# A change to a kernel

A Trainium2 kernel in raw Bass. Each change is traced through the code before it is run; then its result is given, and at the end why.

## The inputs

From the reference program:

~~~python
kernel_name = 'mk_early_fusion_d1_tok_img512_r4_da2f59'
~~~

The reference program's inputs, by name, type and shape:

~~~text
x: float32 [128, 3, 196, 196]
txt: float32 [128, 128, 128]
L0_tok_W: float32 [128, 588]
L0_tok_b: float32 [128]
L0_tok_token: float32 [1, 128]
L0_tok_pos: float32 [197, 128]
L0_attn_Wk: float32 [128, 32]
L0_attn_bk: float32 [32]
L0_attn_Wq: float32 [128, 32]
L0_attn_bq: float32 [32]
L0_attn_Wv: float32 [128, 128]
L0_attn_bv: float32 [128]
L0_attn_set_weights: float32 [4]
L0_attn_pos_freqs: float32 [8]
L0_attn_Wg: float32 [128, 128]
L0_attn_bg: float32 [128]
L0_attn_pos_weight: float32 [1]
L0_attn_Wo: float32 [128, 128]
L0_attn_bo: float32 [128]
L0_ffn_gate_w: float32 [64, 128]
L0_ffn_w1: float32 [64, 128, 64]
L0_ffn_w3: float32 [64, 128, 64]
L0_ffn_w2: float32 [64, 64, 128]
L0_ffn_sw1: float32 [128, 128]
L0_ffn_sw3: float32 [128, 128]
L0_ffn_sw2: float32 [128, 128]
~~~

## The kernel

This version passes the check below. Parts that the changes do not touch are left out, as marked.

~~~python
from contextlib import ExitStack
import numpy as np
import concourse.bass as bass
from concourse import mybir
F32 = mybir.dt.float32
BF16 = mybir.dt.bfloat16
I32 = mybir.dt.int32
U32 = mybir.dt.uint32
ALU = mybir.AluOpType
ACT = mybir.ActivationFunctionType
AX = mybir.AxisListType
B, C, H, G = 128, 3, 196, 14
P = H // G
D = 128
NIMG = G * G + 1
NTXT = 128
L = NIMG + NTXT
SETS, PLANES = 4, 8
HF = SETS * PLANES
E, TOPK, CAP, FH = 64, 2, 256, 64
PAIRS = B // 2
TILE = 128
TILES = [(0, TILE), (TILE, NIMG - TILE), (NIMG, NTXT)]
NT = len(TILES)
T1 = TILES[1][1]
CP = C * P
XW = P + G * H
COPIES = 3
SHIFT = 5
KROWS = COPIES * CP
W_COL, E_COL, P_COL, T_COL = D, D + 2, D + 4, D + 6
ROW = D + 7
SLOTS = E * CAP
TOKENS = B * L
SPARE = 4 * TILE
LN_EPS = 1e-5
ROUTE = 2.5
SIG_M1 = 1.0 / (1.0 + float(np.exp(1.0)))
PI_LOW = 3.1415925
TWO_PI = float(np.float32(2.0) * np.float32(np.pi))
# ... lines 41 to 43 left out
ROUND = 1.5 * 2.0**23
FAR = 1.0e6
CONST = {}
# ... lines 47 to 51 left out
CW = _at
def constants():
    t = np.zeros((128, CW), np.float32)
    def put(name, v):
        a, b = CONST[name]
        t[:, a:b] = v
# ... lines 58 to 80 left out
class Pair:
    def __init__(self, twice, j, c):
        self.twice, self.j, self.c = twice, j, c
    def back(self, n):
        return Pair(self.twice, self.j, self.c - n)
    @property
    def u(self):
        return self.c % 2
    def runs(self):
        return self.j is not None or 0 <= self.c < PAIRS
    def count(self):
        return self.c + 1 if self.j is None else self.twice + (self.c + 1)
    def uses(self):
        return self.c // 2 + 1 if self.j is None else self.j + (self.c // 2 + 1)
    def number(self):
        return self.c if self.j is None else self.twice + self.c
def first(pair):
    return pair.j is None and pair.c == 0
SKEW = 3
AHEAD = 1
HEAD = 4
TAIL0 = PAIRS - 2 * AHEAD
def steps(eng, body):
    for k in range(-AHEAD, HEAD):
        body(Pair(None, None, k))
    with_loop = (TAIL0 - HEAD) // 2
    assert HEAD + 2 * with_loop == TAIL0 and HEAD % 2 == 0
    with eng.Fori(HEAD // 2, HEAD // 2 + with_loop) as j:
        twice = j * 2
        for u in range(2):
            body(Pair(twice, j, u))
    for k in range(TAIL0, PAIRS + SKEW):
        body(Pair(None, None, k))
def wait(eng, sem, pair, back=0):
    q = pair.back(back)
    if q.j is not None or 0 <= q.c < PAIRS:
        eng.wait_ge(sem, q.count())
def wait_dma(eng, sems, pair, each, back=0):
    q = pair.back(back)
    if q.j is not None or q.c >= 0:
        eng.wait_ge(sems[q.u], q.uses() * (16 * each))
class Experts:
    def __init__(self, j, m):
        self.j, self.m = j, m
    def number(self):
        return self.j * 4 + self.m
    def next(self):
        return Experts(self.j, self.m + 1)
    @property
    def u(self):
        return self.m % 2
    @property
    def load(self):
        return self.m % 4
    def fixed(self):
        return isinstance(self.j, int)
def expert_pairs(eng, body):
    turns = E // 8
    for m in range(4):
        body(Experts(0, m))
    with eng.Fori(1, turns - 1) as j:
        for m in range(4):
            body(Experts(j, m))
    for m in range(4):
        body(Experts(turns - 1, m))
def wait_expert(eng, sem, pair, back=0, each=1):
    n = pair.number() + (1 - back)
    if not pair.fixed() or n > 0:
        eng.wait_ge(sem, n * each)
def is_first(pair):
    return pair.fixed() and pair.number() == 0
def is_last(pair):
    return pair.fixed() and pair.number() == E // 2 - 1
def program(nc, t, out, slots_d):
    ctx = ExitStack()
    with ctx:
        def sb(name, shape, dt=F32):
            return ctx.enter_context(nc.sbuf_tensor(name, shape, dt))
        def sem(name):
            return ctx.enter_context(nc.semaphore(name))
        def sems(name):
            return [sem(f"{name}{u}") for u in range(2)]
        const = sb("const", [128, CW])
        def cst(name, p=128):
            a, b = CONST[name]
            return const[0:p, a:b]
        ident = cst("ident")
        w_tok = sb("w_tok", [KROWS, SHIFT, D])
        pos_raw = sb("pos_raw", [128, 2, D])
        tok_col = sb("tok_col", [D, 1])
        b_col = sb("b_col", [D, 1])
        pos_t = sb("pos_t", [D, NIMG])
# ... lines 173 to 191 left out
        setx = sb("setx", [128, 4 * SETS])
        wcol = sb("wcol", [128, 8])
        wn = sb("wn", [128, L])
        freq = sb("freq", [40, 1])
        feat = sb("feat", [40, L])
        pos_a = sb("pos_a", [128, 2 * L])
        half_pi = sb("half_pi", [128, 1])
        pw_col = sb("pw_col", [128, 1])
        neg_half = sb("neg_half", [128, 2 * NT])
        xin = sb("xin", [128, 2, 2, XW])
        h_t = sb("h_t", [D, 2, 2, 2 * TILE])
        h = sb("h", [128, 2, 2, NT, D])
        xh = sb("xh", [128, 2, 2 * NT, D])
        st1 = sb("st1", [128, 2, 2 * NT, 6])
        ms1 = sb("ms1", [128, 2, 2 * NT])
        dm1 = sb("dm1", [128, 2 * NT])
        m21 = sb("m21", [128, 2 * NT])
        dd1 = sb("dd1", [128, 2 * NT])
        vs1 = sb("vs1", [128, 2 * NT])
# ... lines 211 to 262 left out
        sinv = sb("sinv", [128, 2 * NT])
        sl = sb("sl", [D, 2, L])
        su = sb("su", [D, 2, L])
        fin = sb("fin", [128, 2, 2 * NT, D])
        flat_a = a_t[:, :, :, :, :].rearrange("p u s a l -> p (u s a l)")
        w_raw = flat_a[:, 0:CP * P].rearrange("p (a b) -> p a b", b=P)
        w_pad = flat_a[:, CP * P:CP * P + SHIFT * KROWS].rearrange("p (m k) -> p m k", k=KROWS)
        ph = x_t[0:40, :, :, :].rearrange("p u s l -> p (u s) l")
        init_rows = sb("init_rows", [128, 8, ROW])
        flat_x = xin[:, :, :, :].rearrange("p u s w -> p (u s w)")
        at = [0]
        def part(*shape):
            n = int(np.prod(shape))
            a = flat_x[:, at[0]:at[0] + n]
            at[0] += n
            names = "abcd"[:len(shape)]
            return a.rearrange(f"p ({' '.join(names)}) -> p {' '.join(names)}", **dict(zip(names, shape)))
        spare = sb("spare", [128, 3])
        rows = part(4, 4, ROW)
# ... lines 282 to 304 left out
        mate = part(4, 2, CAP)
        ysum = part(4, 2, D)
        bank = ctx.enter_context(nc.psum_tensor("bank", [128, 8, 512], F32))
        s_const, s_wload, s_init, s_small = sem("s_const"), sem("s_wload"), sem("s_init"), sem("s_small")
        s_zero = sem("s_zero")
        s_late, s_wtok = sem("s_late"), sem("s_wtok")
        s_pre_v, s_pre_a, s_pre_p, s_pre_pe = sem("s_pre_v"), sem("s_pre_a"), sem("s_pre_p"), sem("s_pre_pe")
        s_setup = sem("s_setup")
        s_xin, s_txt, s_store, s_scat = sems("s_xin"), sems("s_txt"), sems("s_store"), sems("s_scat")
        s_pad = sem("s_pad")
        names = """pe_toka pe_tok pe_th pe_tx pe_k pe_q pe_va pe_vb pe_ga pe_gb pe_sc pe_ta pe_pa pe_tb pe_pb pe_woa pe_wob
            pe_tx2a pe_tx2b pe_lgt pe_lg pe_ffa pe_ffb pe_pf pe_oa pe_ob
            v_ht v_st1 v_mm1 v_dd1 v_vs1 v_ve1 v_nb1 v_m3a v_m3b v_max v_ma v_mb v_imax v_idx v_hot v_both v_lohi v_rlo v_sgl v_sg
            v_ssum v_sinv v_meta v_fina v_finb v_da v_db v_ea v_eb v_tota v_totb v_cnt v_pick v_place v_over v_slotf v_sloti
            v_carry v_tok v_va v_vb v_qn v_h2a v_h2b v_st2 v_mm2 v_dd2 v_vs2 v_ve2 v_nb2
            a_x2ta a_x2tb a_h a_lgt a_lg a_sia a_sib a_small a_xh a_pa a_pb a_xta a_xtb a_thk a_thq a_ga a_gb a_abs a_sin a_x2
            p_rs1 p_hb p_rs2 p_go p_hbo""".split()
        S = {n: sem(n) for n in names}
        enames = """e_tr e_xt e_z e_silu e_g e_y0 e_sel e_wd e_wm e_w e_cur e_spare e_yv e_comb e_sum
            e_rows e_prep e_psum e_same e_pm e_place e_mate e_mt e_kept e_move e_tok""".split()
        X = {n: sem(n) for n in enames}
        e_load = [sem(f"e_load{i}") for i in range(4)]
        e_add = sem("e_add")
        block = ctx.enter_context(nc.Block())
        N_W = 6
        N_SMALL = 4
        N_LATE = 8 + 4 + 6 + 3
# ... lines 332 to 334 left out
        def _(sp):
            sp.dma_start(w_raw[:, :, :], t["L0_tok_W"].rearrange("h (a b) -> h a b", b=P)).then_inc(s_wload, 16)
            sp.dma_start(const[:, :], t["consts"]).then_inc(s_const, 16)
            sp.dma_start(pos_raw[:, 0, :], t["L0_tok_pos"][0:TILE, :]).then_inc(s_wload, 16)
            sp.dma_start(pos_raw[0:T1, 1, :], t["L0_tok_pos"][TILE:NIMG, :]).then_inc(s_wload, 16)
            sp.dma_start(tok_col[:, :], t["L0_tok_token"].rearrange("o h -> h o")).then_inc(s_wload, 16)
            sp.dma_start(b_col[:, :], t["L0_tok_b"].rearrange("(h o) -> h o", o=1)).then_inc(s_wload, 16)
            sp.dma_start(gate_raw[:, :], t["L0_ffn_gate_w"]).then_inc(s_wload, 16)
            def late_loads():
                for i in range(4):
                    sp.dma_start(bk_col[i * HF:(i + 1) * HF, :], colr("L0_attn_bk")).then_inc(s_late, 16)
                    sp.dma_start(bq_col[i * HF:(i + 1) * HF, :], colr("L0_attn_bq")).then_inc(s_late, 16)
                for i in range(2):
                    sp.dma_start(wk[:, i * HF:(i + 1) * HF], t["L0_attn_Wk"]).then_inc(s_late, 16)
                    sp.dma_start(wq[:, i * HF:(i + 1) * HF], t["L0_attn_Wq"]).then_inc(s_late, 16)
                for name, dst in (("L0_attn_Wv", wv), ("L0_attn_Wg", wg), ("L0_attn_Wo", wo), ("L0_ffn_sw1", sw1),
                                  ("L0_ffn_sw3", sw3), ("L0_ffn_sw2", sw2)):
                    sp.dma_start(dst[:, :], t[name]).then_inc(s_late, 16)
                sp.dma_start(bg_col[:, :], colr("L0_attn_bg")).then_inc(s_late, 16)
                sp.dma_start(bv_row[:, :], row("L0_attn_bv", D)).then_inc(s_late, 16)
                sp.dma_start(bo_row[:, :], row("L0_attn_bo", D)).then_inc(s_late, 16)
            def empty_slots(part):
                sp.wait_ge(s_pre_p, 3)
                init_v = slots_d.rearrange("(n i p) r -> n p i r", p=128, i=8)
                for n in range(part * SLOTS // (128 * 8 * 2), (part + 1) * SLOTS // (128 * 8 * 2)):
                    sp.dma_start(init_v[n], init_rows[:, :, :]).then_inc(s_init, 16)
                if part == 1:
                    sp.dma_start(out[TOKENS:TOKENS + SPARE, :].rearrange("(i p) d -> p i d", p=128), init_rows[:, 0:4, 0:D])\
                        .then_inc(s_init, 16)
            def load(q):
                n = q.number()
                for i in range(2):
                    img = t["x"][bass.ds(n * 2 + i, 1)] if q.j is not None else t["x"][2 * q.c + i:2 * q.c + i + 1]
                    for c in range(C):
                        src = img[:, c].rearrange("o (g r) w -> r (o g) w", r=P)
                        for o in range(COPIES):
                            p0 = o * CP + c * P
                            dst = xin[p0:p0 + P, q.u, i, P - o * SHIFT:XW - o * SHIFT].rearrange("r (g w) -> r g w", w=H)
                            sp.dma_start(dst, src).then_inc(s_xin[q.u], 16)
                txt = t["txt"][bass.ds(n * 2, 2)] if q.j is not None else t["txt"][2 * q.c:2 * q.c + 2]
                return txt
            def body(k):
                q = k.back(-AHEAD)
                if q.runs():
                    wait(sp, S["pe_tok"], q, 2)
                    txt = load(q)
                    wait(sp, S["a_xh"], q, 2)
                    wait(sp, S["p_hb"], q, 2)
                    sp.dma_start(h[:, q.u, :, 2, :], txt.rearrange("s p d -> p s d")).then_inc(s_txt[q.u], 16)
                if first(q):
                    late_loads()
                for part in range(2):
                    if first(k.back(part + 1)):
                        empty_slots(part)
                q = k.back(3)
                if q.runs():
                    wait(sp, S["v_fina"], q)
                    wait(sp, S["v_finb"], q)
                    n = q.number()
                    o = out[bass.ds(n * (2 * L), 2 * L), :] if q.j is not None else out[q.c * 2 * L:(q.c + 1) * 2 * L, :]
                    o = o.rearrange("(s l) d -> l s d", s=2)
                    f = fin[:, q.u, :, :].rearrange("p (s t) d -> p t s d", s=2)
                    for i, (t0, nt) in enumerate(TILES):
                        sp.dma_start(o[t0:t0 + nt], f[0:nt, i]).then_inc(s_store[q.u], 16)
            sp.wait_ge(s_pad, 1)
            steps(sp, body)
            for u in range(2):
                sp.wait_ge(s_scat[u], 16 * 4 * NT * (PAIRS // 2))
                sp.wait_ge(s_store[u], 16 * NT * (PAIRS // 2))
            rows_v = slots_d.rearrange("(a q p) r -> a p q r", p=128, q=4)
            w13_v = [t[n].rearrange("(a e) d h -> a d e h", e=2) for n in ("L0_ffn_w1", "L0_ffn_w3")]
            w2_v = t["L0_ffn_w2"].rearrange("(a e) h d -> a (e h) d", e=2)
            def fetch(q):
                n, b = q.number(), q.load
                wait_expert(sp, X["e_y0"], q, 4)
                wait_expert(sp, X["e_prep"], q, 4)
                one = lambda v: (v[n:n + 1] if q.fixed() else v[bass.ds(n, 1)])
                sp.dma_start(rows[:, b, :, :], one(rows_v).rearrange("o p q r -> (o p) q r")).then_inc(e_load[b], 16)
                for i in range(2):
                    sp.dma_start(w13[:, b, i, :].rearrange("p (e h) -> p e h", e=2),
                                 one(w13_v[i]).rearrange("o d e h -> (o d) e h")).then_inc(e_load[b], 16)
                sp.dma_start(w2[:, b, :], one(w2_v).rearrange("o k d -> (o k) d")).then_inc(e_load[b], 16)
            expert_pairs(sp, fetch)
        @block.gpsimd
        def _(pool):
# ... lines 420 to 428 left out
            def rstd(ve, rs, q, s_ve, s_rs):
                wait(pool, s_ve, q)
                g.tensor_tensor(out=rs[:, q.u], in0=ve[:, q.u], in1=neg_half[:, :], op=ALU.pow).then_inc(s_rs, 1)
            def scatter(q, s):
                for i, (t0, nt) in enumerate(TILES):
                    for r in range(TOPK):
                        g.indirect_dma_start(
                            out=slots_d, out_offset=bass.IndirectOffsetOnAxis(
                                ap=slot[0:nt, q.u, r, s * NT + i:s * NT + i + 1], axis=0),
                            in_=xs[0:nt, q.u, s * NT + i, :], in_offset=None, bounds_check=SLOTS - 1,
                            oob_is_err=False).then_inc(s_scat[q.u], 16)
            def body(k):
                if k.runs():
                    rstd(ve1, rs1, k, S["v_ve1"], S["p_rs1"])
                if k.back(3).runs():
                    wait(pool, S["v_sloti"], k, 3)
                    wait(pool, S["v_meta"], k, 3)
                    if first(k.back(3)):
                        pool.wait_ge(s_init, 16 * (SLOTS // 1024 + 1))
                    wait(pool, S["p_go"], k, 4)
                    g.tensor_tensor(out=spare[:, 2:3], in0=neg_half[:, 0:1], in1=neg_half[:, 1:2], op=ALU.add)\
                        .then_inc(S["p_go"], 1)
                    for s in range(2):
                        scatter(k.back(3), s)
                if k.back(1).runs():
                    rstd(ve2, rs2, k.back(1), S["v_ve2"], S["p_rs2"])
                if k.runs():
                    wait(pool, S["a_xh"], k)
                    wait(pool, S["p_hbo"], k, 1)
                    g.tensor_tensor(out=hb[:, :, :], in0=h[:, k.u].rearrange("p s t d -> p (s t) d"),
                                    in1=xh[:, k.u], op=ALU.add).then_inc(S["p_hb"], 1)
                    wait(pool, S["p_hb"], k)
                    wait(pool, S["v_h2b"], k, 2)
                    g.tensor_tensor(out=hbo[:, k.u], in0=hb[:, :, :],
                                    in1=bo_row[:, :].rearrange("p (o d) -> p o d", o=1).to_broadcast([128, 2 * NT, D]),
                                    op=ALU.add).then_inc(S["p_hbo"], 1)
            steps(pool, body)
            for u in range(2):
                pool.wait_ge(s_store[u], 16 * NT * (PAIRS // 2))
            last_row = pool.to_reg(TOKENS + SPARE - 1)
            def add(q):
                wait_expert(pool, X["e_yv"], q)
                wait_expert(pool, X["e_spare"], q, 1)
                wait_expert(pool, e_add, q, 1, 64)
                g.tensor_tensor(out=spare[:, 0:1], in0=neg_half[:, 0:1], in1=neg_half[:, 1:2], op=ALU.add)\
                    .then_inc(X["e_spare"], 1)
                for m in range(4):
                    src = ysum[:, q.load, m, :] if m < 2 else ye[:, q.load, m, :]
                    g.indirect_dma_start(
                        out=out, out_offset=bass.IndirectOffsetOnAxis(ap=etok[:, q.load, m:m + 1], axis=0),
                        in_=src, in_offset=None, bounds_check=last_row,
                        compute_op=ALU.add).then_inc(e_add, 16)
            expert_pairs(pool, add)
            pool.wait_ge(e_add, (E // 2) * 64)
        @block.scalar
        def _(act):
            a = nc.scalar
            act.wait_ge(s_pre_p, 1)
            for i in range(2):
                act.dma_start(freq[i * 32:i * 32 + PLANES, :], colr("L0_attn_pos_freqs")).then_inc(s_small, 16)
            act.dma_start(setw[:, :], row("L0_attn_set_weights", SETS)).then_inc(s_small, 16)
            act.dma_start(pw_col[:, :], row("L0_attn_pos_weight", 1)).then_inc(s_small, 16)
            act.wait_ge(s_pre_v, 2)
            a.activation(setx[:, SETS:2 * SETS], setx[:, 0:SETS], ACT.Exp, accum_out=wcol[:, 1:2]).then_inc(s_pre_a, 1)
            a.activation(wcol[:, 2:3], pw_col[:, :], ACT.Exp, scale=-1.0).then_inc(s_pre_a, 1)
            act.wait_ge(s_pre_v, 3)
            a.activation(feat[0:PLANES, :], ph[0:PLANES, 1, :], ACT.Sin)
            a.activation(feat[32:40, :], ph[32:40, 1, :], ACT.Sin).then_inc(s_pre_a, 1)
            act.wait_ge(s_setup, 1)
            def position_part(y, s, done, ready, used):
                wait(act, S[ready], y)
                wait(act, S[used], y, 1)
                a.activation(pos_o[:, s, :], bank[:, 1 if s == 0 else 3, 0:L], ACT.Copy).then_inc(S[done], 1)
            def body(k):
                y, z = k.back(1), k.back(2)
                if k.runs():
                    wait(act, S["pe_th"], k)
                    wait(act, S["p_hb"], k, 2)
                    wait(act, S["v_st1"], k, 2)
                    a.activation(h[:, k.u, :, 0:2, :], bank[:, 7, :].rearrange("p (s t d) -> p s t d", s=2, t=2),
                                 ACT.Copy).then_inc(S["a_h"], 1)
                if z.runs():
                    wait(act, S["v_nb2"], z)
                    wait_dma(act, s_scat, z, 4 * NT, 2)
                    wait(act, S["pe_tx2b"], z, 2)
                    for i in range(2 * NT):
                        ins = a.activation(xs[:, z.u, i, 0:D], h2[:, z.u, i, :], ACT.Identity,
                                           bias=nb2[:, z.u, i:i + 1], scale=rs2[:, z.u, i:i + 1])
                    ins.then_inc(S["a_x2"], 1)
                if y.runs():
                    position_part(y, 0, "a_pa", "pe_pa", "v_tota")
                if z.runs():
                    for s, (done, ready) in enumerate((("a_x2ta", "pe_tx2a"), ("a_x2tb", "pe_tx2b"))):
                        if s == 0:
                            wait(act, S["pe_lgt"], z, 1)
                            wait(act, S["pe_ffb"], z, 1)
                        wait(act, S[ready], z)
                        a.activation(x2_t[:, s, :], bank[:, 4 + s, 0:L], ACT.Copy).then_inc(S[done], 1)
                if y.runs():
                    position_part(y, 1, "a_pb", "pe_pb", "v_totb")
                if k.runs():
                    wait(act, S["v_nb1"], k)
                    wait(act, S["pe_tx"], k, 2)
                    for i in range(2 * NT):
                        ins = a.activation(xh[:, k.u, i, :], h[:, k.u, i // NT, i % NT, :], ACT.Identity,
                                           bias=nb1[:, k.u, i:i + 1], scale=rs1[:, k.u, i:i + 1])
                    ins.then_inc(S["a_xh"], 1)
                if z.runs():
                    wait(act, S["pe_lgt"], z)
                    wait(act, S["pe_lg"], z, 1)
                    a.activation(lg_t[:, :], bank[:, 4, 0:L], ACT.Copy).then_inc(S["a_lgt"], 1)
                if z.runs():
                    for s, (done, ready, used) in enumerate((("a_sia", "pe_ffa", "v_m3a"), ("a_sib", "pe_ffb", "v_m3b"))):
                        wait(act, S[ready], z)
                        wait(act, S[used], z, 1)
                        a.activation(sl[:, s, :], bank[:, 6 if s == 0 else 1, 0:L], ACT.Silu).then_inc(S[done], 1)
                    wait(act, S["pe_lg"], z)
                    wait(act, S["v_imax"], z, 1)
                    a.activation(lg[:, :, :].rearrange("p (s t) e -> p t s e", s=2),
                                 bank[:, 7, 0:2 * NT * E].rearrange("p (t s e) -> p t s e", s=2, e=E), ACT.Copy).then_inc(S["a_lg"], 1)
                if k.runs():
                    wait(act, S["pe_tx"], k)
                    wait(act, S["pe_gb"], k, 2)
                    for s, (b, done) in enumerate(((3, "a_xta"), (7, "a_xtb"))):
                        a.activation(x_t[:, k.u, s, :], bank[:, b, 0:L], ACT.Copy).then_inc(S[done], 1)
                    wait(act, S["a_abs"], k, 2)
                    wait(act, S["pe_k"], k)
                    a.activation(ph_t[:, k.u, 0, :], bank[:, 6, 0:L], ACT.Tanh, bias=bk_col[:, :]).then_inc(S["a_thk"], 1)
                    wait(act, S["pe_q"], k)
                    a.activation(ph_t[:, k.u, 1, :], bank[:, 0, 0:L], ACT.Tanh, bias=bq_col[:, :]).then_inc(S["a_thq"], 1)
                    wait(act, S["a_thk"], k)
                    wait(act, S["a_thq"], k)
                    wait(act, S["a_sin"], k, 2)
                    a.activation(ph_a[:, k.u, :, :], ph_t[:, k.u, :, :], ACT.Abs, bias=cst("delta")).then_inc(S["a_abs"], 1)
                    wait(act, S["v_ea"], k, 2)
# ... lines 564 to 579 left out
            def expert(q):
                wait_expert(act, X["e_tr"], q)
                wait_expert(act, X["e_z"], q, 2)
                a.activation(xe_t[:, q.u, :], bank[:, q.u, :], ACT.Copy).then_inc(X["e_xt"], 1)
                wait_expert(act, X["e_z"], q)
                wait_expert(act, X["e_g"], q, 2)
                a.activation(ae[:, q.u, :], bank[:, 2 + q.u, 0:CAP], ACT.Silu).then_inc(X["e_silu"], 1)
            expert_pairs(act, expert)
        @block.tensor
        def _(pe):
# ... lines 590 to 599 left out
            def position_products():
                pe.wait_ge(s_pre_a, 3)
                mm(bank[:, 2, 0:L], feat[:, 0:TILE], feat[:, :], start=True, stop=True)
                mm(bank[:, 3, 0:L - TILE], feat[:, TILE:2 * TILE], feat[:, TILE:L], start=True, stop=False,
                   skip_group_check=True)
                mm(bank[:, 3, L - TILE:L], feat[:, NIMG:L], feat[:, NIMG:L], start=False, stop=True,
                   skip_group_check=True).then_inc(s_pre_pe, 1)
                pe.wait_ge(s_setup, 1)
            def project(y, s, src, done, free):
                wait(pe, S[src], y)
                wait(pe, S[free], y, 1)
                for i, (t0, _) in enumerate(TILES):
                    ins = mm(bank[:, 4 + s, i * D:(i + 1) * D], tot[:, s, t0:t0 + TILE], wo[:, :],
                             start=True, stop=True)
                ins.then_inc(S[done], 1)
            def scores(y, i):
                t0 = TILES[i][0]
                for s in range(2):
                    r = slice(64 * s, 64 * s + 64)
                    dst = (bank[:, 2 + 2 * s, 0:L], bank[:, 3 + 2 * s, 0:L - TILE], bank[:, 3 + 2 * s, L - TILE:L])[i]
                    ins = mm(dst, kq[r, y.u, 0, t0:t0 + TILE], qn[r, y.u, t0:L], start=(i < 2), stop=(i != 1),
                             skip_group_check=True)
                return ins
            def position_out(y, s, done):
                for i, (t0, nt) in enumerate(TILES):
                    c0 = (0, L, L + L - TILE)[i]
                    ins = mm(bank[:, 2 * s + 1, t0:L], v[0:nt, y.u, s, i, :], pos_a[0:nt, c0:c0 + L - t0],
                             start=(i == 0), stop=(i == NT - 1))
                ins.then_inc(S[done], 1)
            def phase_out(y, s, ready, done):
                wait(pe, S[ready], y)
                for i, (t0, nt) in enumerate(TILES):
                    c0 = (0, L, L + L - TILE)[i]
                    ins = mm(bank[:, 2 * s, t0:L], v[0:nt, y.u, s, i, :],
                             a_t[0:nt, y.u, s].rearrange("p a l -> p (a l)")[:, c0:c0 + L - t0],
                             start=(i == 0), stop=(i == NT - 1))
                ins.then_inc(S[done], 1)
            def body(k):
                y, z, w = k.back(1), k.back(2), k.back(3)
                if k.runs():
                    wait_dma(pe, s_xin, k, 2 * C * COPIES)
                    if first(k):
                        pe.wait_ge(s_wtok, 1)
                    wait(pe, S["a_thq"], k, 1)
                    wait(pe, S["v_va"], k, 1)
                    for s, done in enumerate(("pe_toka", "pe_tok")):
                        for m in range(SHIFT):
                            r = slice(0, KROWS if m + (COPIES - 1) * SHIFT < P else KROWS - CP)
                            ins = mm(bank[:, s, 0:NIMG], w_tok[r, m, :], xin[r, k.u, s, m:m + P * (NIMG - 1) + 1:P],
                                     start=(m == 0), stop=(m == SHIFT - 1))
                        ins.then_inc(S[done], 1)
                if first(k):
                    position_products()
                if y.runs():
                    wait(pe, S["a_sin"], y)
                    wait(pe, S["v_qn"], y)
                    wait(pe, S["v_vb"], y)
                    wait(pe, S["a_ga"], y)
                    wait(pe, S["v_fina"], y, 2)
                    wait(pe, S["v_finb"], y, 2)
                    scores(y, 0)
                if k.runs():
                    wait(pe, S["v_ht"], k)
                    wait(pe, S["a_gb"], k, 1)
                    for s in range(2):
                        for i in range(2):
                            ins = tr(bank[:, 7, (2 * s + i) * D:(2 * s + i + 1) * D],
                                     h_t[:, k.u, s, i * TILE:(i + 1) * TILE], ident)
                    ins.then_inc(S["pe_th"], 1)
                if y.runs():
                    scores(y, 1)
                    scores(y, 2).then_inc(S["pe_sc"], 1)
                if y.runs():
                    wait(pe, S["v_ht"], y, -1)
                    position_out(y, 0, "pe_pa")
                if w.runs():
                    wait(pe, S["v_both"], w)
                    wait(pe, S["a_thk"], w, -2)
                    wait(pe, S["a_sia"], w)
                    flat = both[:, :, :].rearrange("p t e -> p (t e)")
                    n = 2 * NT + 1
                    mm(bank[:, 6, 0:n * E], below[:, :], flat, start=True, stop=False)
                    for i in range(2 * NT):
# ... lines 683 to 688 left out
                if z.runs():
                    wait(pe, S["a_x2"], z)
                    wait(pe, S["v_mb"], z, -1)
                    wait(pe, S["v_fina"], z, 1)
# ... lines 693 to 701 left out
                if z.runs():
                    wait(pe, S["a_x2ta"], z)
                    wait(pe, S["a_x2tb"], z)
                    for s in range(2):
                        ins = mm(bank[E * s:E * s + E, 4, 0:L], gate_t[:, :], x2_t[:, s, :], start=True, stop=True)
                    ins.then_inc(S["pe_lgt"], 1)
                    wait(pe, S["v_cnt"], z, 1)
                    wait(pe, S["a_thk"], z, -1)
                    mm(bank[:, 6, 0:L], sw1[:, :], x2_t[:, 0, :], start=True, stop=True)
                    wait(pe, S["v_da"], z, -1)
                    wait(pe, S["v_m3a"], z, 1)
                    mm(bank[:, 0, 0:L], sw3[:, :], x2_t[:, 0, :], start=True, stop=True).then_inc(S["pe_ffa"], 1)
                    wait(pe, S["a_pa"], z, -1)
                    wait(pe, S["a_sib"], z, 1)
                    mm(bank[:, 1, 0:L], sw1[:, :], x2_t[:, 1, :], start=True, stop=True)
                    mm(bank[:, 5, 0:L], sw3[:, :], x2_t[:, 1, :], start=True, stop=True).then_inc(S["pe_ffb"], 1)
                    wait(pe, S["a_lgt"], z)
                    wait(pe, S["a_gb"], z, -1)
                    wait(pe, S["a_h"], z, -2)
                    wait(pe, S["a_lg"], z, 1)
                    for i, (t0, _) in enumerate(TILES):
                        ins = tr(bank[:, 7, i * TILE:(i + 1) * TILE], lg_t[:, t0:t0 + TILE], ident)
# ... lines 724 to 726 left out
                if k.runs():
                    wait(pe, S["a_xh"], k)
                    wait(pe, S["a_pb"], k, 1)
                    wait(pe, S["a_lg"], k, 2)
                    for s, b in enumerate((3, 7)):
# ... lines 732 to 766 left out
            def turn(q):
                pe.wait_ge(e_load[q.load], (q.j + (q.m // 4 + 1)) * 64)
                wait_expert(pe, X["e_xt"], q, 2)
                for i in range(4):
                    ins = tr(bank[:, q.u, i * TILE:(i + 1) * TILE], rows[:, q.load, i, 0:D], ident)
                ins.then_inc(X["e_tr"], 1)
            def hidden(q):
                wait_expert(pe, X["e_xt"], q)
                wait_expert(pe, X["e_g"], q, 2)
                for i in range(2):
                    for e in range(2):
                        ins = mm(bank[64 * e:64 * e + 64, 2 + q.u, i * CAP:(i + 1) * CAP],
                                 w13[:, q.load, i, e * FH:(e + 1) * FH], xe_t[:, q.u, e * CAP:(e + 1) * CAP],
                                 start=True, stop=True)
                ins.then_inc(X["e_z"], 1)
            def result(q):
                wait_expert(pe, X["e_g"], q)
                wait_expert(pe, X["e_tok"], q, 2)
                wait_expert(pe, X["e_yv"], q, 2)
                for i in range(2):
                    for e in range(2):
                        r = slice(64 * e, 64 * e + 64)
                        ins = mm(bank[:, 4 + 2 * e + q.u, i * D:(i + 1) * D], ge[r, q.u, i * TILE:(i + 1) * TILE],
                                 w2[r, q.load, :], start=True, stop=True)
                ins.then_inc(X["e_y0"], 1)
            def combine(q, back):
                u, b = (q.m - back) % 2, (q.m - back) % 4
                wait_expert(pe, X["e_mt"], q, back)
                wait_expert(pe, X["e_tok"], q, back)
                for i in range(2):
                    for m in range(2):
                        ins = mm(bank[:, 4 + u, CAP + i * D:CAP + (i + 1) * D], mate[:, b, m, i * TILE:(i + 1) * TILE],
                                 ye[:, b, 2 + m, :], start=(m == 0), stop=(m == 1))
                ins.then_inc(X["e_comb"], 1)
# ... lines 801 to 815 left out
        def _(dve):
            vv = nc.vector
            TS, TT, STT = vv.tensor_scalar, vv.tensor_tensor, vv.scalar_tensor_tensor
            chain = [0]
            def link(ins):
                chain[0] += 1
                ins.then_inc(s_zero, 1)
                dve.wait_ge(s_zero, chain[0])
            vv.memset(w_pad[:, SHIFT - 1, (COPIES - 1) * CP:KROWS], 0.0)
            vv.memset(xin[:, :, :, 0:P], 0.0).then_inc(s_pad, 1)
            vv.memset(h_t[:, :, :, NIMG:2 * TILE], 0.0)
            vv.memset(both[:, 2 * NT, :], 0.0)
            vv.memset(carry[:, 1, :], 0.0)
            vv.memset(ones[:, :], 1.0)
            vv.memset(half_pi[:, :], float(np.pi / 2))
            for i in range(4):
                vv.memset(ecur[:, 1, i:i + 1], float(i // 2 - 2))
            link(vv.memset(feat[:, :], 0.0))
            dve.wait_ge(s_wload, 16 * N_W)
# ... lines 835 to 844 left out
            link(vv.reduce_max(wcol[:, 0:1], setw[:, :], AX.X))
            TS(setx[:, 0:SETS], setw[:, :], wcol[:, 0:1], None, ALU.subtract).then_inc(s_pre_v, 1)
            dve.wait_ge(s_pre_pe, 1)
            for m in range(SHIFT):
# ... lines 849 to 859 left out
            link(TS(ph[:, 2, :], ph[:, 3, :], -1.0, float(np.pi / 2), ALU.mult, ALU.add))
            TS(ph[:, 1, :], ph[:, 2, :], -PI_LOW, PI_LOW, ALU.max, ALU.min).then_inc(s_pre_v, 1)
            dve.wait_ge(s_pre_a, 2)
            link(vv.reciprocal(wcol[:, 3:4], wcol[:, 1:2]))
            link(TS(setx[:, 2 * SETS:3 * SETS], setx[:, SETS:2 * SETS], wcol[:, 3:4], None, ALU.mult))
            link(TT(setx[:, 3 * SETS:4 * SETS], setx[:, 2 * SETS:3 * SETS], cst("sel"), ALU.mult))
            link(vv.reduce_sum(wcol[:, 4:5], setx[:, 3 * SETS:4 * SETS], AX.X))
            TS(wn[:, :], cst("invn"), wcol[:, 4:5], None, ALU.mult)
            link(TS(wcol[:, 5:6], wcol[:, 2:3], 1.0, None, ALU.add))
            link(vv.reciprocal(wcol[:, 6:7], wcol[:, 5:6]))
            dve.wait_ge(s_pre_pe, 2)
            TS(pos_t[:, 1:NIMG], bank[:, 4, 1:NIMG], b_col[:, :], None, ALU.add)
            TS(pos_t[:, 0:1], bank[:, 4, 0:1], tok_col[:, :], None, ALU.add)
            vv.tensor_copy(gate_t[:, :], bank[:, 5, 0:E])
            dve.wait_ge(s_late, 16 * N_LATE)
            TS(bg_half[:, :], bg_col[:, :], 0.5, None, ALU.mult)
            dve.wait_ge(s_pre_pe, 3)
            link(STT(pos_a[:, 0:L], bank[:, 2, 0:L], wcol[:, 6:7], cst("maskn")[:, 0:L], ALU.mult, ALU.mult))
            link(STT(pos_a[:, L:2 * L], bank[:, 3, 0:L], wcol[:, 6:7], cst("maskn")[:, L:2 * L], ALU.mult, ALU.mult))
            vv.memset(wcol[:, 7:8], 0.0).then_inc(s_setup, 1)
            stats = {"1": (st1, ms1, dm1, m21, dd1, vs1, ve1), "2": (st2, ms2, dm2, m22, dd2, vs2, ve2)}
            def moments(q, n):
                st, ms, dm, m2, dd, vs, ve = stats[n]
                mean, square = (1, 4), (2, 5)
                wait(dve, S["v_st" + n], q)
                TT(ms[:, q.u], st[:, q.u, :, mean[0]], st[:, q.u, :, mean[1]], ALU.add)
                TT(dm[:, :], st[:, q.u, :, mean[0]], st[:, q.u, :, mean[1]], ALU.subtract)
                TT(m2[:, :], st[:, q.u, :, square[0]], st[:, q.u, :, square[1]], ALU.add).then_inc(S["v_mm" + n], 1)
            def square(q, n):
                st, ms, dm, m2, dd, vs, ve = stats[n]
                wait(dve, S["v_mm" + n], q)
                TT(dd[:, :], dm[:, :], dm[:, :], ALU.mult).then_inc(S["v_dd" + n], 1)
            def total(q, n):
                st, ms, dm, m2, dd, vs, ve = stats[n]
                wait(dve, S["v_dd" + n], q)
                STT(vs[:, :], dd[:, :], D / 4.0, m2[:, :], ALU.mult, ALU.add).then_inc(S["v_vs" + n], 1)
            def scaled(q, n):
                st, ms, dm, m2, dd, vs, ve = stats[n]
                wait(dve, S["v_vs" + n], q)
                TS(ve[:, q.u], vs[:, :], 1.0 / D, LN_EPS, ALU.mult, ALU.add).then_inc(S["v_ve" + n], 1)
            def mask(y, s, done):
                wait(dve, S["pe_sc"], y)
                wait(dve, S["pe_ta" if s == 0 else "pe_tb"], y, 2)
                TT(a_t[:, y.u, s, :, :], bank[:, 2 + 2 * s:4 + 2 * s, 0:L],
                   cst("mask").rearrange("p (a l) -> p a l", a=2), ALU.mult).then_inc(S[done], 1)
            def add_shared(z, s, done, ready):
                wait(dve, S[ready], z)
                TT(fin[:, z.u, s * NT:(s + 1) * NT, :], bank[:, 4 + s, 0:NT * D].rearrange("p (t d) -> p t d", d=D),
                   h2[:, z.u, s * NT:(s + 1) * NT, :], ALU.add).then_inc(S[done], 1)
            def bias_scale(q, ms, rs, nb, s_rs, s_nb):
                wait(dve, s_rs, q)
                STT(nb[:, q.u, :], ms[:, q.u, :], -0.5, rs[:, q.u, :], ALU.mult, ALU.mult).then_inc(s_nb, 1)
            def mix(y, s, pt, ap, d, e, f, used):
                wait(dve, S[pt], y)
                wait(dve, S[ap], y)
                TT(dif[:, s, :], bank[:, 2 * s, 0:L], pos_o[:, s, :], ALU.subtract).then_inc(S[d], 1)
                if s == 0:
                    wait(dve, S["a_gb"], y)
                wait(dve, S[d], y)
                STT(gdif[:, s, :], gt[:, y.u, s, :], 1.0, dif[:, s, :], ALU.add, ALU.mult).then_inc(S[e], 1)
                wait(dve, S[e], y)
                wait(dve, S[used], y, 1)
                STT(tot[:, s, :], pos_o[:, s, :], 2.0, gdif[:, s, :], ALU.mult, ALU.add).then_inc(S[f], 1)
            def body(k):
                y, z, w = k.back(1), k.back(2), k.back(3)
                if k.runs():
                    wait(dve, S["pe_th"], k, 2)
                    for s, ready in enumerate(("pe_toka", "pe_tok")):
                        wait(dve, S[ready], k)
                        ins = TT(h_t[:, k.u, s, 0:NIMG], bank[:, s, 0:NIMG], pos_t[:, :], ALU.add)
                    ins.then_inc(S["v_ht"], 1)
                if z.runs():
                    bias_scale(z, ms2, rs2, nb2, S["p_rs2"], S["v_nb2"])
                if k.runs():
                    wait_dma(dve, s_txt, k, 1)
                    for i in (2, NT + 2, 0, 1, NT, NT + 1):
                        if i == 0:
                            wait(dve, S["a_h"], k)
                        ins = vv.bn_stats(st1[:, k.u, i, :], h[:, k.u, i // NT, i % NT, :])
                    ins.then_inc(S["v_st1"], 1)
# ... lines 940 to 977 left out
                if z.runs():
                    for s, (a, f, done, prev) in enumerate((("a_sia", "pe_ffa", "v_m3a", "pe_oa"),
                                                            ("a_sib", "pe_ffb", "v_m3b", "pe_ob"))):
                        wait(dve, S[prev], z, 1)
                        wait(dve, S[a], z)
                        TT(su[:, s, :], sl[:, s, :], bank[:, 0 if s == 0 else 5, 0:L], ALU.mult).then_inc(S[done], 1)
                    wait(dve, S["v_tok"], z, 1)
                    wait(dve, S["a_lg"], z)
                    TS(tokn[:, z.u, :], tokn[:, 1 - z.u, :], 2.0 * L, None, ALU.add).then_inc(S["v_tok"], 1)
                    for i in range(2 * NT):
                        ins = vv.max(top[:, i, :], lg[:, i, :])
# ... lines 989 to 1108 left out
            def gated(q):
                wait_expert(dve, X["e_silu"], q)
                wait_expert(dve, X["e_y0"], q, 2)
                TT(ge[:, q.u, :], ae[:, q.u, :], bank[:, 2 + q.u, CAP:2 * CAP], ALU.mult).then_inc(X["e_g"], 1)
            def weighted(q):
                wait_expert(dve, X["e_w"], q)
                wait_expert(dve, X["e_y0"], q)
                wait_expert(dve, e_add, q, 4, 64)
                for i in range(4):
                    TS(ye[:, q.load, i, :], bank[:, 4 + 2 * (i // 2) + q.u, (i % 2) * D:(i % 2 + 1) * D],
                       ew[:, q.u, i:i + 1], None, ALU.mult)
                wait_expert(dve, X["e_prep"], q)
                vv.tensor_copy(etok[:, q.load, :], etokf[:, q.u, :]).then_inc(X["e_tok"], 1)
            def finish(q, back):
                u, b = (q.m - back) % 2, (q.m - back) % 4
                wait_expert(dve, X["e_comb"], q, back)
                TT(ysum[:, b, :, :], bank[:, 4 + u, CAP:CAP + 2 * D].rearrange("p (i d) -> p i d", d=D),
                   ye[:, b, 0:2, :], ALU.add).then_inc(X["e_yv"], 1)
# ... lines 1127 to 1140 left out
_INS = ['x', 'txt', 'L0_tok_W', 'L0_tok_b', 'L0_tok_token', 'L0_tok_pos', 'L0_attn_Wk', 'L0_attn_bk', 'L0_attn_Wq',
# ... lines 1142 to 1144 left out
def build(nc, arrays):
    t = {n: nc.dram_tensor(f"in_{n}", a.shape, F32, kind="ExternalInput").ap() for n, a in arrays.items()}
    out = nc.dram_tensor("out_rows", (TOKENS + SPARE, D), F32, kind="ExternalOutput").ap()
    slots_d = nc.dram_tensor("slot_rows", (SLOTS, ROW), F32, kind="Internal").ap()
    program(nc, t, out, slots_d)
def kernel(**inputs):
    import concourse.bacc as _bacc
    from concourse.bass_utils import run_bass_kernel_spmd as _run
    nc = _bacc.Bacc("TRN2", target_bir_lowering=False, num_devices=1)
    arrays = {n: np.ascontiguousarray(inputs[n]) for n in _INS}
    arrays["consts"] = constants()
    build(nc, arrays)
    r = _run(nc, [{f"in_{n}": a for n, a in arrays.items()}], core_ids=[0])
    return r.results[0]["out_rows"][0:TOKENS].reshape(B, L, D)
~~~

## The check

Each version is built for the chip and then run in the instruction-level simulator with its race detector on. The run must end, and the outputs must be finite and agree with the reference within bounds. A version can fail by a data race, a semaphore race, a deadlock, NaN or inf, wrong values, a read of memory that it has not written, or a refusal by the build. The simulator fills memory that was never written with NaN and refuses most reads of bytes that still belong to an earlier tile.

## Change 1, to the kernel above

~~~diff
--- before.py
+++ after.py
@@ -24,7 +24,9 @@
 NT = len(TILES)
 T1 = TILES[1][1]
 CP = C * P
-XW = P + G * H
+XW = G * H
+PATCHES = G * G
+CHUNKS = [(0, 5), (5, 5), (10, 4)]
 COPIES = 3
 SHIFT = 5
 KROWS = COPIES * CP
@@ -97,11 +99,11 @@
 def first(pair):
     return pair.j is None and pair.c == 0
 SKEW = 3
-AHEAD = 1
+AHEAD = 3
 HEAD = 4
-TAIL0 = PAIRS - 2 * AHEAD
-def steps(eng, body):
-    for k in range(-AHEAD, HEAD):
+TAIL0 = PAIRS - 4
+def steps(eng, body, begin=0):
+    for k in range(begin, HEAD):
         body(Pair(None, None, k))
     with_loop = (TAIL0 - HEAD) // 2
     assert HEAD + 2 * with_loop == TAIL0 and HEAD % 2 == 0
@@ -198,7 +200,10 @@
         half_pi = sb("half_pi", [128, 1])
         pw_col = sb("pw_col", [128, 1])
         neg_half = sb("neg_half", [128, 2 * NT])
-        xin = sb("xin", [128, 2, 2, XW])
+        img = sb("img", [128, 2 * XW + XW + 2 * 2 * SHIFT * PATCHES])
+        raw = img[0:2 * CP, 0:2 * XW].rearrange("p (u w) -> p u w", u=2)
+        cols = img[0:2 * CP, 2 * XW:3 * XW].rearrange("p (b t) -> p b t", b=P)
+        xk = img[0:KROWS, 3 * XW:].rearrange("p (u s m t) -> p u s m t", u=2, s=2, m=SHIFT)
         h_t = sb("h_t", [D, 2, 2, 2 * TILE])
         h = sb("h", [128, 2, 2, NT, D])
         xh = sb("xh", [128, 2, 2 * NT, D])
@@ -269,7 +274,7 @@
         w_pad = flat_a[:, CP * P:CP * P + SHIFT * KROWS].rearrange("p (m k) -> p m k", k=KROWS)
         ph = x_t[0:40, :, :, :].rearrange("p u s l -> p (u s) l")
         init_rows = sb("init_rows", [128, 8, ROW])
-        flat_x = xin[:, :, :, :].rearrange("p u s w -> p (u s w)")
+        flat_x = img
         at = [0]
         def part(*shape):
             n = int(np.prod(shape))
@@ -311,13 +316,13 @@
         s_pre_v, s_pre_a, s_pre_p, s_pre_pe = sem("s_pre_v"), sem("s_pre_a"), sem("s_pre_p"), sem("s_pre_pe")
         s_setup = sem("s_setup")
         s_xin, s_txt, s_store, s_scat = sems("s_xin"), sems("s_txt"), sems("s_store"), sems("s_scat")
-        s_pad = sem("s_pad")
-        names = """pe_toka pe_tok pe_th pe_tx pe_k pe_q pe_va pe_vb pe_ga pe_gb pe_sc pe_ta pe_pa pe_tb pe_pb pe_woa pe_wob
+        s_spread = sems("s_spread")
+        names = """pe_tok pe_th pe_tx pe_k pe_q pe_va pe_vb pe_ga pe_gb pe_sc pe_ta pe_pa pe_tb pe_pb pe_woa pe_wob
             pe_tx2a pe_tx2b pe_lgt pe_lg pe_ffa pe_ffb pe_pf pe_oa pe_ob
             v_ht v_st1 v_mm1 v_dd1 v_vs1 v_ve1 v_nb1 v_m3a v_m3b v_max v_ma v_mb v_imax v_idx v_hot v_both v_lohi v_rlo v_sgl v_sg
             v_ssum v_sinv v_meta v_fina v_finb v_da v_db v_ea v_eb v_tota v_totb v_cnt v_pick v_place v_over v_slotf v_sloti
             v_carry v_tok v_va v_vb v_qn v_h2a v_h2b v_st2 v_mm2 v_dd2 v_vs2 v_ve2 v_nb2
-            a_x2ta a_x2tb a_h a_lgt a_lg a_sia a_sib a_small a_xh a_pa a_pb a_xta a_xtb a_thk a_thq a_ga a_gb a_abs a_sin a_x2
+            a_d0 a_d1 a_d2 a_x2ta a_x2tb a_h a_lgt a_lg a_sia a_sib a_small a_xh a_pa a_pb a_xta a_xtb a_thk a_thq a_ga a_gb a_abs a_sin a_x2
             p_rs1 p_hb p_rs2 p_go p_hbo""".split()
         S = {n: sem(n) for n in names}
         enames = """e_tr e_xt e_z e_silu e_g e_y0 e_sel e_wd e_wm e_w e_cur e_spare e_yv e_comb e_sum
@@ -364,24 +369,34 @@
             def load(q):
                 n = q.number()
                 for i in range(2):
-                    img = t["x"][bass.ds(n * 2 + i, 1)] if q.j is not None else t["x"][2 * q.c + i:2 * q.c + i + 1]
+                    one = t["x"][bass.ds(n * 2 + i, 1)] if q.j is not None else t["x"][2 * q.c + i:2 * q.c + i + 1]
                     for c in range(C):
-                        src = img[:, c].rearrange("o (g r) w -> r (o g) w", r=P)
-                        for o in range(COPIES):
-                            p0 = o * CP + c * P
-                            dst = xin[p0:p0 + P, q.u, i, P - o * SHIFT:XW - o * SHIFT].rearrange("r (g w) -> r g w", w=H)
-                            sp.dma_start(dst, src).then_inc(s_xin[q.u], 16)
-                txt = t["txt"][bass.ds(n * 2, 2)] if q.j is not None else t["txt"][2 * q.c:2 * q.c + 2]
-                return txt
+                        src = one[:, c].rearrange("o (g r) w -> r (o g) w", r=P)
+                        dst = raw[i * CP + c * P:i * CP + (c + 1) * P, q.u, :].rearrange("r (g w) -> r g w", w=H)
+                        sp.dma_start(dst, src).then_inc(s_xin[q.u], 16)
+            def spread(q):
+                for n, (b0, nb) in enumerate(CHUNKS):
+                    wait(sp, S[f"a_d{n}"], q)
+                    for i in range(2):
+                        sp.dma_start(xk[n * CP:(n + 1) * CP, q.u, i, 0:nb, :], cols[i * CP:(i + 1) * CP, b0:b0 + nb, :])\
+                            .then_inc(s_spread[q.u], 16)
             def body(k):
-                q = k.back(-AHEAD)
+                q = k.back(-3)
+                if q.runs():
+                    wait(sp, S["a_d2"], q, 2)
+                    load(q)
+                q = k.back(-1)
+                if q.runs():
+                    wait(sp, S["a_xh"], q, 2)
+                    wait(sp, S["p_hb"], q, 2)
+                    n = q.number()
+                    txt = t["txt"][bass.ds(n * 2, 2)] if q.j is not None else t["txt"][2 * q.c:2 * q.c + 2]
+                    sp.dma_start(h[:, q.u, :, 2, :], txt.rearrange("s p d -> p s d")).then_inc(s_txt[q.u], 16)
+                q = k.back(-2)
                 if q.runs():
                     wait(sp, S["pe_tok"], q, 2)
-                    txt = load(q)
-                    wait(sp, S["a_xh"], q, 2)
-                    wait(sp, S["p_hb"], q, 2)
-                    sp.dma_start(h[:, q.u, :, 2, :], txt.rearrange("s p d -> p s d")).then_inc(s_txt[q.u], 16)
-                if first(q):
+                    spread(q)
+                if first(k):
                     late_loads()
                 for part in range(2):
                     if first(k.back(part + 1)):
@@ -396,8 +411,7 @@
                     f = fin[:, q.u, :, :].rearrange("p (s t) d -> p t s d", s=2)
                     for i, (t0, nt) in enumerate(TILES):
                         sp.dma_start(o[t0:t0 + nt], f[0:nt, i]).then_inc(s_store[q.u], 16)
-            sp.wait_ge(s_pad, 1)
-            steps(sp, body)
+            steps(sp, body, -AHEAD)
             for u in range(2):
                 sp.wait_ge(s_scat[u], 16 * 4 * NT * (PAIRS // 2))
                 sp.wait_ge(s_store[u], 16 * NT * (PAIRS // 2))
@@ -483,11 +497,20 @@
         @block.scalar
         def _(act):
             a = nc.scalar
+            def column_major(q):
+                wait_dma(act, s_xin, q, 2 * C)
+                wait_dma(act, s_spread, q, 2 * len(CHUNKS), 1)
+                for n, (b0, nb) in enumerate(CHUNKS):
+                    a.activation(cols[:, b0:b0 + nb, :],
+                                 raw[:, q.u, :].rearrange("p (t b) -> p b t", b=P)[:, b0:b0 + nb, :], ACT.Copy)\
+                        .then_inc(S[f"a_d{n}"], 1)
             act.wait_ge(s_pre_p, 1)
             for i in range(2):
                 act.dma_start(freq[i * 32:i * 32 + PLANES, :], colr("L0_attn_pos_freqs")).then_inc(s_small, 16)
             act.dma_start(setw[:, :], row("L0_attn_set_weights", SETS)).then_inc(s_small, 16)
             act.dma_start(pw_col[:, :], row("L0_attn_pos_weight", 1)).then_inc(s_small, 16)
+            for c in range(2):
+                column_major(Pair(None, None, c))
             act.wait_ge(s_pre_v, 2)
             a.activation(setx[:, SETS:2 * SETS], setx[:, 0:SETS], ACT.Exp, accum_out=wcol[:, 1:2]).then_inc(s_pre_a, 1)
             a.activation(wcol[:, 2:3], pw_col[:, :], ACT.Exp, scale=-1.0).then_inc(s_pre_a, 1)
@@ -501,6 +524,8 @@
                 a.activation(pos_o[:, s, :], bank[:, 1 if s == 0 else 3, 0:L], ACT.Copy).then_inc(S[done], 1)
             def body(k):
                 y, z = k.back(1), k.back(2)
+                if k.back(-2).runs():
+                    column_major(k.back(-2))
                 if k.runs():
                     wait(act, S["pe_th"], k)
                     wait(act, S["p_hb"], k, 2)
@@ -637,17 +662,15 @@
             def body(k):
                 y, z, w = k.back(1), k.back(2), k.back(3)
                 if k.runs():
-                    wait_dma(pe, s_xin, k, 2 * C * COPIES)
+                    wait_dma(pe, s_spread, k, 2 * len(CHUNKS))
                     if first(k):
                         pe.wait_ge(s_wtok, 1)
                     wait(pe, S["a_thq"], k, 1)
-                    wait(pe, S["v_va"], k, 1)
-                    for s, done in enumerate(("pe_toka", "pe_tok")):
-                        for m in range(SHIFT):
-                            r = slice(0, KROWS if m + (COPIES - 1) * SHIFT < P else KROWS - CP)
-                            ins = mm(bank[:, s, 0:NIMG], w_tok[r, m, :], xin[r, k.u, s, m:m + P * (NIMG - 1) + 1:P],
-                                     start=(m == 0), stop=(m == SHIFT - 1))
-                        ins.then_inc(S[done], 1)
+                    for m in range(SHIFT):
+                        r = slice(0, KROWS if m + (COPIES - 1) * SHIFT < P else KROWS - CP)
+                        ins = mm(bank[:, 0, 0:2 * PATCHES], w_tok[r, m, :], xk[r, k.u, :, m, :],
+                                 start=(m == 0), stop=(m == SHIFT - 1))
+                    ins.then_inc(S["pe_tok"], 1)
                 if first(k):
                     position_products()
                 if y.runs():
@@ -670,6 +693,7 @@
                     scores(y, 1)
                     scores(y, 2).then_inc(S["pe_sc"], 1)
                 if y.runs():
+                    wait(pe, S["v_va"], y)
                     wait(pe, S["v_ht"], y, -1)
                     position_out(y, 0, "pe_pa")
                 if w.runs():
@@ -822,7 +846,6 @@
                 ins.then_inc(s_zero, 1)
                 dve.wait_ge(s_zero, chain[0])
             vv.memset(w_pad[:, SHIFT - 1, (COPIES - 1) * CP:KROWS], 0.0)
-            vv.memset(xin[:, :, :, 0:P], 0.0).then_inc(s_pad, 1)
             vv.memset(h_t[:, :, :, NIMG:2 * TILE], 0.0)
             vv.memset(both[:, 2 * NT, :], 0.0)
             vv.memset(carry[:, 1, :], 0.0)
@@ -869,7 +892,9 @@
             link(vv.reciprocal(wcol[:, 6:7], wcol[:, 5:6]))
             dve.wait_ge(s_pre_pe, 2)
             TS(pos_t[:, 1:NIMG], bank[:, 4, 1:NIMG], b_col[:, :], None, ALU.add)
-            TS(pos_t[:, 0:1], bank[:, 4, 0:1], tok_col[:, :], None, ALU.add)
+            for u in range(2):
+                for s in range(2):
+                    TS(h_t[:, u, s, 0:1], bank[:, 4, 0:1], tok_col[:, :], None, ALU.add)
             vv.tensor_copy(gate_t[:, :], bank[:, 5, 0:E])
             dve.wait_ge(s_late, 16 * N_LATE)
             TS(bg_half[:, :], bg_col[:, :], 0.5, None, ALU.mult)
@@ -924,10 +949,10 @@
                 y, z, w = k.back(1), k.back(2), k.back(3)
                 if k.runs():
                     wait(dve, S["pe_th"], k, 2)
-                    for s, ready in enumerate(("pe_toka", "pe_tok")):
-                        wait(dve, S[ready], k)
-                        ins = TT(h_t[:, k.u, s, 0:NIMG], bank[:, s, 0:NIMG], pos_t[:, :], ALU.add)
-                    ins.then_inc(S["v_ht"], 1)
+                    wait(dve, S["pe_tok"], k)
+                    TT(h_t[:, k.u, :, 1:NIMG], bank[:, 0, 0:2 * PATCHES].rearrange("p (s t) -> p s t", s=2),
+                       pos_t[:, 1:NIMG].rearrange("p (o t) -> p o t", o=1).to_broadcast([D, 2, PATCHES]), ALU.add)\
+                        .then_inc(S["v_ht"], 1)
                 if z.runs():
                     bias_scale(z, ms2, rs2, nb2, S["p_rs2"], S["v_nb2"])
                 if k.runs():
~~~

### Trace

1. The diff, hunk by hunk.
 - Constants: `XW` goes from 2758 to 2744; `PATCHES` = 196; `CHUNKS` = (0,5),(5,5),(10,4).
 - `AHEAD` = 3, `TAIL0 = PAIRS - 4` = 60; `steps` gains `begin=0`, so only SP starts early.
 - `xin` becomes `img`, holding `raw` (84 partitions, 2 slots), `cols` (84, one slot) and `xk` (126 partitions, 2 slots). `flat_x = img`.
 - `s_pad` and `pe_toka` go; `s_spread`, `a_d0`, `a_d1` and `a_d2` come.
 - SP: `load` writes `raw`; the new `spread` copies `cols` to `xk`; the body loads pair k+3, the text of k+1, spreads k+2; `late_loads` moves from `first(q)` with q = k+1 to `first(k)`.
 - ACT: `column_major` turns `raw` into `cols`, twice in the preamble and then for k+2 in the body.
 - PE: five matmuls into bank 0, 392 columns; the `v_va` wait moves to before `position_out`.
 - DVE: the `xin` memset goes; column 0 of `h_t` is written once; one add per pair replaces two.

2. Loop extents. HEAD = 4 and TAIL0 = 60 give `with_loop` = 28, and 4 + 56 = 60, so the assert holds. The old TAIL0 was 62, with 29 turns. The loop runs j = 2..31, with k = 4..59; the tail runs 60..66. In the tail k+3 reaches 63 at k = 60, and `runs()` stops it afterwards. In the loop k+3 is at most 62, so no unguarded load passes the last pair.

3. Operand sizes. `img` holds 3·2744 + 20·196 = 12152 floats against 4·2758 = 11032, so 4480 more bytes per partition. The total cannot be formed from the printed lines. The matmul moving size is 2·196 = 392, at most 512, in one bank of 2 KiB (1568 bytes). Row slices: m + 10 < 14 holds for m = 0..3, giving 126 rows; m = 4 gives 84.

4. Are all read bytes of `xk` written? Chunk 0 fills rows 0..41 with m 0..4, chunk 1 rows 42..83 with m 0..4, chunk 2 rows 84..125 with m 0..3. The read at m = 4 stops at row 84. Every byte read has a writer.

5. `h_t` column 0. The DVE writes it in all four (u, s) places after `pe_pre` 2, and the new add writes 1..196. Columns 197..255 come from the memset. PE reads after `v_ht`, which a later instruction of the in-order DVE queue raises. Nothing else visible writes column 0. The add takes one PSUM input and one SBUF input, which VectorE allows.

6. `cols` reuse. `column_major(q)` waits with `wait_dma(act, s_spread, q, 2 * len(CHUNKS), 1)`, that is, for all six copies of pair q-1. Each of them adds 16, and the wait value is uses·96: pair 0 gives 96 on slot 0. As the Trainium skill's DMA page has it, only the full increments show the data landed, and the full count is asked for. The single `cols` slot is guarded.

7. `raw` reuse. Load of q waits `a_d2` of q-2, whose ACT instruction is the third and last reader in FIFO order. `a_d2` alone suffices, because the skill calls the ScalarE queue strict FIFO, with completion of the last carried by its own semaphore.

8. Now the start of SP, run by hand.
 - k = -3: load(0), no wait, since pair -2 does not run. The text pair is -2 and the spread pair -1, so neither runs.
 - k = -2: load(1). `spread(0)` waits `a_d0..2` ≥ 1. ACT gives these in its preamble, from `column_major(Pair(None, None, 0))`, after `s_pre_p` and `s_xin[0]` = 96. That is satisfiable.
 - k = -1: load(2) waits `a_d2` ≥ 1. Text of pair 0. `spread(1)` waits `a_d*` ≥ 2, from the preamble's second `column_major`, which waits for spread(0). Satisfiable.
 - k = 0: load(3) waits `a_d2` ≥ 2, satisfied. Text of pair 1: q-2 is -1, no wait. Then q = 2: `wait(sp, S["pe_tok"], q, 2)` asks for `pe_tok` ≥ 1, and `spread(2)` begins with `wait(sp, S["a_d0"], q)`, so `a_d0` ≥ 3. Only after that comes `if first(k): late_loads()`.

9. Can `a_d0` reach 3 at that point? The ACT preamble loop is `for c in range(2)`, which gives counts 1 and 2 only. The third comes from `if k.back(-2).runs(): column_major(k.back(-2))` in ACT's body at k = 0. ACT calls `steps` with begin 0 (its call lies in the omitted body, but no earlier k would change what follows), and before the body definition ACT issues `act.wait_ge(s_setup, 1)`. So `a_d0` = 3 needs `s_setup` = 1.

10. Who raises `s_setup`? DVE, on `vv.memset(wcol[:, 7:8], 0.0).then_inc(s_setup, 1)`. Earlier on the same queue stands `dve.wait_ge(s_late, 16 * N_LATE)`, with N_LATE = 8+4+6+3 = 21, so 336.

11. Who raises `s_late`? The printed `late_loads` issues 4·2 = 8, 2·2 = 4, 6 and 3 DMAs, that is exactly 21, all of them on SP. It is called only under `first(k)`, true at k = 0 alone, since `first` asks `pair.c == 0` and no j. The count matches 336 with nothing to spare, so no other issuer is needed or implied.

12. Closing the circle: SP at k = 0 stands at `a_d0` ≥ 3 (or earlier at `pe_tok`); ACT stands at `s_setup` ≥ 1; DVE stands at `s_late` ≥ 336; `s_late` needs SP to pass the spread. None can move. In the old code `first(q)` with q = k+1 fired at k = -1, and the body at k = -1 held no wait on anything behind `s_setup`, which is why that order ran. PE stops too, at its own `pe.wait_ge(s_setup, 1)` in `position_products`, after issuing `pe_tok` of pair 0.

13. Could the SP queue let the late DMAs pass a blocked wait? No: `wait_ge` sits on the issuing sequencer, and the skill says any semaphore wait of a DMA happens there before dispatch. The DMAs after it are never issued.

14. Remaining places, briefly. The moved `v_va` wait: bank 1 is no longer written by the token matmuls, and `position_out(y, 0)` writes bank 1 after waiting `v_va` of y, so the DVE reader implied there is kept ahead; the producing lines are partly left out (body). Bank 0 keeps its `a_thq` wait; `v_ht` of y+1 still precedes `phase_out`. The removed `s_pad` wait guarded only the memset of padding, which is gone.

15. Weighing. Up to the stall only the preamble and pairs 0 and 1 have run, and steps 4 to 7 show their accesses ordered. The space total remains open, but growth is small. The cycle SP → ACT → DVE → SP in steps 8 to 12 holds on every schedule, from printed lines alone. The forecast is that the run stops in the first body turn, with no engine able to proceed: a deadlock.

Verdict before the run: it deadlocks (chance of passing: 3 in 100).

### Result

The version deadlocked.

~~~text
DeadlockException: Deadlock detected!
simulate(): machine quiescent with 22 timeline(s) still parked — deadlock:
  core 0 I-107: parked on SemWait { wait: SyncWait { sync_type: semaphore, id: 197, ant_name: Some("a_d0"), wait_mode: sem_ge_imm, wait_value: Some(3), wait_reg: None }, receive_overhead_ns: 0 }
  core 0 I-1255: parked on SemWait { wait: SyncWait { sync_type: semaphore, id: 111, ant_name: Some("s_setup"), wait_mode: sem_ge_imm, wait_value: Some(1), wait_reg: None }, receive_overhead_ns: 4 }
  core 0 I-2123: parked on SemWait { wait: SyncWait { sync_type: semaphore, id: 111, ant_name: Some("s_setup"), wait_mode: sem_ge_imm, wait_value: Some(1), wait_reg: None }, receive_overhead_ns: 12 }
  core 0 I-3822: parked on SemWait { wait: SyncWait { sync_type: semaphore, id: 105, ant_name: Some("s_late"), wait_mode: sem_ge_imm, wait_value: Some(336), wait_reg: None }, receive_overhead_ns: 7 }
[cut]
~~~

## Trying a fix

Steps 8 to 12 found this fault. The message matches: `a_d0` at 3 is SP's wait in `spread(2)`, the two `s_setup` waits fit ACT and PE, and `s_late` at 336 is DVE's. The list is cut. `late_loads` must precede `spread` at k = 0.

~~~diff
--- before.py
+++ after.py
@@ -393,10 +393,10 @@
                     txt = t["txt"][bass.ds(n * 2, 2)] if q.j is not None else t["txt"][2 * q.c:2 * q.c + 2]
                     sp.dma_start(h[:, q.u, :, 2, :], txt.rearrange("s p d -> p s d")).then_inc(s_txt[q.u], 16)
+                if first(k):
+                    late_loads()
                 q = k.back(-2)
                 if q.runs():
                     wait(sp, S["pe_tok"], q, 2)
                     spread(q)
-                if first(k):
-                    late_loads()
                 for part in range(2):
                     if first(k.back(part + 1)):
~~~

At k = 0, SP's waits ahead of `late_loads` ask only for work of the ACT preamble, `a_d2` ≥ 2 at most. The 21 loads then bring `s_late` to 336, DVE raises `s_setup`, and ACT produces `a_d0` = 3. Counts and space do not change. Later turns of `spread` wait for PE and ACT work whose inputs SP issued earlier. The risk is a fault that the stall hid, such as a race on bank 0 or 1 in left-out lines. Chance of passing: 85 in 100.

The patched version passed the check.

The pass confirms that issuing the 21 loads before `spread(2)` breaks the circle; the patched version was not run on a chip. The patch cures the fault with one block moved and no wait added or dropped. The change stays whole. The moved `v_va` wait was not tested alone, so the pass does not prove it needed. No printed line shows another place to mend.

## Why change 1 failed

A `wait_ge` on SP holds back every DMA written after it, so loads that setup needs cannot stand behind a wait whose producer needs setup; this follows from the code. Before the change, `first(q)` with q = k + 1 issued them ahead of any wait on ACT's body. A chip would hang as well (not run): the Trainium skill's hang page lists an unsatisfiable set of semaphore waits as a cause.

The trace in hindsight. The forecast was right, by the true cause; steps 8 to 12 decided it.

Step 2 is false in "The loop runs j = 2..31": `Fori(HEAD // 2, HEAD // 2 + with_loop)` with 28 turns from 2 gives j = 2..29, which is what k = 4..59 needs. Step 15 is false in "only the preamble and pairs 0 and 1 have run": step 8 itself has load(2) and load(3) issued, and PE had stopped inside its first body turn. Step 5 misnames a semaphore: its `pe_pre` is `s_pre_pe` in the code.

The open space total is settled for the builder, since the version built and ran. Step 14 on `v_va` and step 9 on ACT's `steps` call rested partly on left-out lines; the patched version's pass raises no fault there.

To carry over. When DMAs are moved later on a queue, or waits are added ahead of them, list every wait now ahead of them on that queue and follow each to its producer, checking that the producer does not need those DMAs, directly or through another engine.
